# A change to a kernel

A Trainium2 kernel in Tile. Each change is traced through the code before it is run; then its result is given, and at the end why.

## The inputs

From the reference program:

~~~python
kernel_name = 'mk_decoder_postln_d4_seqx_r8_d1dc69'
~~~

The reference program's inputs, by name, type and shape:

~~~text
x: float32 [8, 128, 128]
ctx_1024: float32 [8, 128, 128]
mask_Bx1xSxS2_bk1: bool [8, 1, 128, 128]
L0_attn_Wk: float32 [128, 128]
L0_attn_Wv: float32 [128, 128]
L0_attn_Wr: float32 [128, 128]
L0_attn_time_decay: float32 [128]
L0_attn_time_first: float32 [128]
L0_xattn_gamma_media: float32 [128]
L0_xattn_beta_media: float32 [128]
L0_xattn_gamma_lat: float32 [128]
L0_xattn_beta_lat: float32 [128]
L0_xattn_Wq: float32 [128, 1024]
L0_xattn_bq: float32 [1024]
L0_xattn_Wkv: float32 [128, 2048]
L0_xattn_bkv: float32 [2048]
L0_xattn_Wo: float32 [1024, 128]
L0_xattn_bo: float32 [128]
L0_ffn_router_w: float32 [8, 128]
L0_ffn_w13: float32 [8, 128, 512]
L0_ffn_w2: float32 [8, 256, 128]
L1_attn_rot_w: float32 [3, 128]
L1_attn_scale: float32 [1]
L1_attn_bias: float32 []
L1_xattn_Wq: float32 [128, 128]
L1_xattn_bq: float32 [128]
L1_xattn_Wk: float32 [128, 128]
L1_xattn_bk: float32 [128]
L1_xattn_Wv: float32 [128, 128]
L1_xattn_bv: float32 [128]
L1_xattn_Wo: float32 [128, 128]
L1_xattn_bo: float32 [128]
L1_ffn_w_gate: float32 [384, 128]
L1_ffn_w_up: float32 [384, 128]
L1_ffn_w_down: float32 [128, 384]
L2_attn_mix_k: float32 [1, 1, 128]
L2_attn_mix_v: float32 [1, 1, 128]
L2_attn_mix_r: float32 [1, 1, 128]
L2_attn_W_key: float32 [128, 128]
L2_attn_W_value: float32 [128, 128]
L2_attn_W_receptance: float32 [128, 128]
L2_attn_W_output: float32 [128, 128]
L2_attn_time_decay: float32 [16]
L2_attn_time_first: float32 [16]
L2_xattn_wq: float32 [128, 128]
L2_xattn_bq: float32 [128]
L2_xattn_wk: float32 [128, 128]
L2_xattn_bk: float32 [128]
L2_xattn_wv: float32 [128, 128]
L2_xattn_bv: float32 [128]
L2_xattn_wo: float32 [128, 128]
L2_xattn_bo: float32 [128]
L2_ffn_ln1_w: float32 [128]
L2_ffn_ln2_w: float32 [128]
L2_ffn_wq: float32 [128, 128]
L2_ffn_wk: float32 [128, 64]
L2_ffn_wv: float32 [128, 64]
L2_ffn_wo: float32 [128, 128]
L2_ffn_router_w: float32 [128, 8]
L2_ffn_w_gate: float32 [8, 128, 448]
L2_ffn_w_up: float32 [8, 128, 448]
L2_ffn_w_down: float32 [8, 448, 128]
L3_attn_A_log: float32 [64]
L3_attn_WB: float32 [64, 128]
L3_attn_WC: float32 [128, 64]
L3_attn_D: float32 [128]
L3_attn_Wg: float32 [64, 128]
L3_attn_bg: float32 [64]
L3_attn_Wout: float32 [128, 128]
L3_attn_bout: float32 [128]
L3_attn_gamma: float32 [128]
L3_attn_beta: float32 [128]
L3_ffn_router_w: float32 [160, 128]
L3_ffn_expert_bias: float32 [160]
L3_ffn_w_gate: float32 [160, 64, 128]
L3_ffn_w_down: float32 [160, 128, 64]
L3_ffn_w_gate_shared: float32 [64, 128]
L3_ffn_w_down_shared: float32 [128, 64]
~~~

## The kernel

This version passes the check below. Parts that the changes do not touch are left out, as marked.

~~~python
from contextlib import ExitStack, nullcontext
import numpy as np
import concourse.bass as bass
import concourse.tile as tile
from concourse import bass_isa, mybir
from concourse._compat import with_exitstack
F32 = mybir.dt.float32
BF16 = mybir.dt.bfloat16
U8 = mybir.dt.uint8
U32 = mybir.dt.uint32
I32 = mybir.dt.int32
AF = mybir.ActivationFunctionType
ALU = mybir.AluOpType
AX = mybir.AxisListType
PSUM = bass.MemoryType.PSUM
DRAM = bass.MemoryType.DRAM
P = 128
B = 8
T = 128
D = 128
NT = B * T
NH = 16
HD = 8
FMAX = float(np.finfo(np.float32).max)
FMIN = float(np.finfo(np.float32).tiny)
ROUND = 12582912.0
MASKED = -3.0e38
SCALE0 = float(np.float32(P ** -0.5))
RSQRT8 = float(np.float32(1.0) / np.sqrt(np.float32(8.0)))
CONST = {}
# ... lines 31 to 37 stand in the diff
    ("causal", 128),
    ("cos", 128),
    ("sin", 128),
    ("tri", 64),
    ("tidx", 128),
    ("ones", 128),
    ("below", 80),
    ("index", 1),
):
    CONST[_name] = (_at, _at + _n)
    _at += _n
# ... lines 49 to 51 left out
for _name, _n in (
# ... lines 53 to 57 left out
    ("bq0", 8),
    ("bk0", 8),
    ("bv0", 8),
    ("rot_c", 3),
    ("rot_s", 3),
    ("scale1", 1),
    ("bias1", 1),
    ("bq1", 1),
    ("bk1", 1),
    ("bq2", 1),
    ("bk2", 1),
# ... lines 69 to 76 stand in the diff
    ("beta3", 1),
    ("a_log", 1),
    ("bg", 1),
):
    VEC[_name] = (_at, _at + _n)
    _at += _n
NVEC = _at
ROW = {}
_at = 0
for _name, _n in (
    ("bo0", 128),
# ... lines 88 to 93 left out
    ("bv2", 128),
    ("bo2", 128),
# ... lines 96 to 102 left out
SQUARE = [
    "L0k", "L0r", "L0v",
    "x1q", "x1k", "x1v", "x1o",
    "a2k", "a2v", "a2r", "a2o",
# ... lines 107 to 133 left out
UP_BY = ((mybir.EngineType.Pool, 0, 6), (mybir.EngineType.DVE, 6, 8))
DOWN_BY = (
    (mybir.EngineType.SP, 0, 3), (mybir.EngineType.Activation, 3, 6),
    (mybir.EngineType.Pool, 6, 7), (mybir.EngineType.DVE, 7, 8),
# ... lines 138 to 141 left out
def tile_decoder(
# ... lines 143 to 151 left out
    rows: bass.AP,
# ... lines 153 to 162 left out
):
# ... lines 164 to 166 left out
    work = ctx.enter_context(tc.tile_pool(name="work", bufs=3))
    small = ctx.enter_context(tc.tile_pool(name="small", bufs=6))
    before_l3 = ctx.enter_context(ExitStack())
    stream = before_l3.enter_context(tc.tile_pool(name="stream", bufs=5))
    mid = before_l3.enter_context(tc.tile_pool(name="mid", bufs=1))
    third = before_l3.enter_context(tc.tile_pool(name="third", bufs=1))
    ps_tr = ctx.enter_context(tc.tile_pool(name="ps_tr", bufs=2, space=PSUM))
    ps_out = ctx.enter_context(tc.tile_pool(name="ps_out", bufs=2, space=PSUM))
    banks = ctx.enter_context(ExitStack())
    def two_pools():
        nonlocal ps_mm, ps_sc
        ps_mm = banks.enter_context(tc.tile_pool(name="ps_mm", bufs=2, space=PSUM))
        ps_sc = banks.enter_context(tc.tile_pool(name="ps_sc", bufs=2, space=PSUM))
    ps_mm = ps_sc = None
    two_pools()
    dram = ctx.enter_context(tc.tile_pool(name="dram", bufs=1, space=DRAM))
    xT0 = state.tile([P, NT], F32, tag="xT", name="xT_in")
# ... lines 184 to 213 left out
    def cst(name):
        a, b = CONST[name]
        return const_sb[:, a:b]
    def vec(name, n=P, at=0, cols=1):
        a = VEC[name][0] + at
        return vec_sb[:n, a : a + cols]
# ... lines 220 to 222 left out
    def sq(name):
        return sq_sb[:, SQUARE.index(name), :]
# ... lines 225 to 245 left out
    def tile_of(pool, tag, shape=None, bufs=None):
        return pool.tile(shape or [P, NT], F32, tag=tag, name=tag, bufs=bufs)
    turn = [0]
    def copy(dst, src):
        turn[0] += 1
        if turn[0] % 2:
            nc.vector.tensor_copy(dst, src)
        else:
            nc.scalar.copy(dst, src)
    def mm(dst, lhsT, rhs, start=True, stop=True):
        nc.tensor.matmul(dst, lhsT, rhs, start=start, stop=stop)
    def half(ap, i):
        return ap[:, i * 512 : (i + 1) * 512]
    def tok(ap, b):
        return ap[:, b * T : (b + 1) * T]
    def spread(ap, n):
        return ap.unsqueeze(2).to_broadcast([ap.shape[0], ap.shape[1], n])
    def repeat(ap, n):
        return ap.unsqueeze(1).to_broadcast([ap.shape[0], n, ap.shape[1]])
    def project(lhsT, rhs, evac, m=P):
        for i in range(2):
            ps = ps_mm.tile([P, 512], F32, tag="mm", name="ps_proj")
            mm(ps[:m], lhsT, half(rhs, i))
            evac(i, ps[:m])
    def to_T(src, evac):
        ps = ps_tr.tile([P, 4, P], F32, tag="tr", name="ps_T")
# ... lines 272 to 280 left out
    def normed(dst, src):
        mv = small.tile([P, 4, 2], F32, tag="ln_mv", name="ln_mv")
        for i in range(4):
            st = small.tile([P, 6], F32, tag="ln_st", name="ln_st")
# ... lines 285 to 302 left out
    def biased(x, name, biases=None):
        xb = work.tile([P, B, D], F32, tag="xb", name="xb", bufs=1)
        nc.gpsimd.tensor_tensor(xb, x, repeat(row(name) if biases is None else biases, B), ALU.add)
        return xb
    class Finish:
        def __init__(self, resid, last=False, turned=True, of=None):
            self.resid, self.last, self.stats = resid, last, {}
            of = of or state
            self.x = of.tile([P, B, D], F32, tag="x", name="x_nat")
            self.xT = of.tile([P, NT], F32, tag="xT", name="x_T") if turned and not last else None
        def norm(self, i, delta, scale=None):
            part = slice(4 * i, 4 * i + 4)
            h = delta
            if self.resid is not None:
                h = work.tile([P, 4, D], F32, tag="fin_h", name="fin_h", bufs=2)
                if scale is None:
                    nc.vector.tensor_tensor(h, delta, self.resid[:, part, :], ALU.add)
                elif scale.shape[1] == 1:
                    nc.vector.scalar_tensor_tensor(h, delta, scale, self.resid[:, part, :], ALU.mult, ALU.add)
                else:
                    for j in range(4):
                        nc.vector.scalar_tensor_tensor(
                            h[:, j, :], delta[:, j, :], scale[:, j : j + 1], self.resid[:, 4 * i + j, :],
                            ALU.mult, ALU.add,
                        )
            self.stats[i] = normed(self.x[:, part, :], h)
            if self.last:
                nc.sync.dma_start(out=out[:, part, :], in_=self.x[:, part, :])
        def turn(self, i):
            if not self.last:
                to_T(
                    self.x[:, 4 * i : 4 * i + 4, :],
                    lambda ps: nc.scalar.copy(half(self.xT, i), ps.rearrange("p a b -> p (a b)")),
                )
    def finish(resid, delta, last=False):
        f = Finish(resid, last)
        for i in range(2):
            f.norm(i, delta(i))
            f.turn(i)
        return f.x, f.xT
    def mm_out(lhsT, rhs, i, n=P):
        ps = ps_out.tile([P, 4, D], F32, tag="out", name="ps_o")
        for j in range(4):
            mm(ps[:, j, :], tok(lhsT, 4 * i + j)[:n], rhs)
        return ps
    def softmax8(lg):
        n = lg.shape[1]
        def few(tag, shape):
            return small.tile(shape, F32, tag=f"{tag}{n}", name=tag, bufs=2)
# ... lines 352 to 364 left out
    def top2(xt, rw, eps, bs=range(B)):
        n = len(bs)
        def few(tag, shape, bufs=2):
            return small.tile(shape, F32, tag=f"{tag}{n}", name=tag, bufs=bufs)
# ... lines 369 to 372 left out
        shape = [P, n, 8, 8]
        other = pr.unsqueeze(2).to_broadcast(shape)
        own = pr.unsqueeze(3).to_broadcast(shape)
# ... lines 376 to 403 left out
    def attention16(pool, qT, kT, values, heads, hm, mask_of, done, between=None):
# ... lines 405 to 407 left out
        ps, pT, avs, o, sh = {}, {}, {}, {}, {}
        def scores(b):
# ... lines 410 to 416 left out
            for g in range(4):
                rows = slice(32 * g, 32 * g + 32)
# ... lines 419 to 502 left out
    quantT = mid.tile([P, 9, P], F32, name="quantT")
    def quantized_weights(pool):
        blocks = quant_sb.rearrange("p a (c k) -> p (a c) k", k=32)
        am = pool.tile([P, 36], F32, name="wq_am")
        nc.vector.tensor_reduce(am, blocks, AX.X, ALU.max, apply_absolute_value=True)
# ... lines 508 to 522 left out
    class FirstAttention:
        def __init__(self, pool, x, xT):
            self.xT = xT
            self.f = Finish(x, turned=False)
            w = tile_of(pool, "l0_w", [P, 1])
            nc.scalar.activation(w, vec("decay0"), AF.Exp)
            self.nw = tile_of(pool, "l0_nw", [P, 1])
            nc.vector.tensor_scalar_mul(self.nw, w, -1.0)
            self.r, self.s = tile_of(pool, "l0_r"), tile_of(pool, "l0_s")
        def inner(self, i):
            pr = ps_mm.tile([P, 512], F32, tag="mm", name="ps_proj")
            mm(pr, sq("L0r"), half(self.xT, i))
            nc.scalar.activation(half(self.r, i), pr, AF.Sigmoid)
            pk = ps_sc.tile([P, 512], F32, tag="sc", name="ps_k")
# ... lines 537 to 542 left out
        def outer(self, i):
            self.f.norm(i, mm_out(self.s, sq("L0v"), i))
# ... lines 545 to 555 left out
                ps = ps_mm.tile([P, 4, P], F32, tag="mm", name="ps_w")
# ... lines 557 to 565 left out
            ps = ps_sc.tile([P, 3, 8], F32, tag="sc", name="ps_b")
# ... lines 567 to 572 left out
            ps = ps_mm.tile([P, D], F32, tag="mm", name="ps_r")
# ... lines 574 to 587 left out
    class Rows:
        def __init__(self, src, i, stats=None):
            self.src, self.i, self.given = src, i, stats
            self.n = work.tile([P, 4, D], F32, tag="x0_n", name="x0_n", bufs=2)
            self.mv = small.tile([P, 4, 2], F32, tag="ln_mv", name="ln_mv")
        def stats(self, j):
            st = small.tile([P, 6], F32, tag="ln_st", name="ln_st")
# ... lines 595 to 618 left out
    class ContextAttention:
        def __init__(self, pool, x):
            self.pool = pool
            self.qs, self.pTs, self.oTs, self.sc, self.outs = {}, {}, {}, {}, {}
            self.xb = work.tile([P, B, D], F32, tag="xb", name="xb", bufs=1)
            self.x = x
            self.f = Finish(self.xb)
            self.cq = tile_of(pool, "x0_c", [P, B, 8], bufs=1)
        def biased(self, i):
            part = slice(4 * i, 4 * i + 4)
            nc.gpsimd.tensor_tensor(self.xb[:, part, :], self.x[:, part, :], repeat(row0, 4), ALU.add)
# ... lines 630 to 634 left out
        def queries(self, b):
            q = tile_of(self.pool, "x0_q", [P, 8, T])
            for g in range(2):
                ps = ps_mm.tile([P, 4, T], F32, tag="mm", name="ps_q")
                for j in range(4):
                    mm(ps[:, j, :], qk0[:, 4 * g + j, :], kvT[:, b, 1, :])
                four = slice(4 * g, 4 * g + 4)
                nc.vector.tensor_tensor(q[:, four, :], ps, spread(bias0[:, 0, four], T), ALU.add)
            self.qs[b] = q
        def scores(self, u):
            b, hp = divmod(u, 4)
            ps = ps_sc.tile([P, 2, 256], F32, tag="sc", name="ps_s")
# ... lines 647 to 682 left out
            po = ps_mm.tile([P, 4, T], F32, tag="mm", name="ps_oT")
# ... lines 684 to 714 left out
    class FirstExperts:
        def __init__(self, pool, x, xT):
            self.pool, self.xT, self.hT = pool, xT, {}
            self.f = Finish(x, of=third)
            self.acc = tile_of(pool, "e_acc", [P, B, D], bufs=1)
            nc.gpsimd.memset(self.acc, 0.0)
            self.w, self.loaded = {}, {}
# ... lines 722 to 733 left out
                pg = ps_mm.tile([P, 512], F32, tag="mm", name="ps_g")
                mm(pg, t[:, c * P : (c + 1) * P], half(self.xT, i))
                pu = ps_sc.tile([P, 512], F32, tag="sc", name="ps_u")
# ... lines 737 to 754 left out
        def norm(self, i):
            self.f.norm(i, self.acc[:, 4 * i : 4 * i + 4, :])
# ... lines 757 to 788 left out
            pg = ps_mm.tile([P, 512], F32, tag="mm", name="ps_g")
            mm(pg, gate, half(xt, i))
            pu = ps_sc.tile([P, 512], F32, tag="sc", name="ps_u")
# ... lines 792 to 803 left out
        with tc.manual_schedule(engines={mybir.EngineType.PE}):
# ... lines 805 to 824 left out
    class RotatedAttention:
        def __init__(self, pool, x, xT):
# ... lines 827 to 852 left out
        def project(self, i):
            for n, dst, engine in ((0, self.q, nc.scalar.copy), (1, self.k, nc.vector.tensor_copy)):
                ps = ps_out.tile([P, 512], F32, tag="out", name="ps_proj")
                mm(ps, self.rot[:, n, :], half(self.xT, i))
                dst[i] = tile_of(self.pool, f"l1_{n}", [P, 512], bufs=1)
                engine(dst[i], ps)
        def values(self, i):
            self.v[i] = tile_of(self.pool, "l1_v", [P, 4, D], bufs=1)
            nc.scalar.copy(self.v[i], mm_out(self.xT, self.rot[:, 2, :], i))
# ... lines 862 to 880 left out
        def outputs(self, i):
# ... lines 882 to 891 left out
            den, rd = (small.tile([P, 4], F32, tag="l1_" + t, name="l1_" + t) for t in ("den", "rd"))
# ... lines 893 to 896 left out
    class ContextAttention16:
        def __init__(self, pool, x, xT, pre, bq, bk, bv, bo, mask_of):
            self.pool, self.x, self.xT, self.pre, self.mask_of = pool, x, xT, pre, mask_of
            self.bq, self.bk, self.bv, self.bo = bq, bk, bv, bo
            self.qT, self.kT = tile_of(pool, "xa_q", bufs=1), tile_of(pool, "xa_k", bufs=1)
            self.xb = work.tile([P, B, D], F32, tag="xb", name="xb", bufs=1)
            self.f = Finish(self.xb)
        def biased(self, i):
            part = slice(4 * i, 4 * i + 4)
            nc.gpsimd.tensor_tensor(self.xb[:, part, :], self.x[:, part, :], repeat(row(self.bo), 4), ALU.add)
        def keys(self, i):
            ps = ps_out.tile([P, 512], F32, tag="out", name="ps_proj")
            mm(ps, sq(self.pre + "k"), half(ctxT_sb, i))
            nc.scalar.activation(half(self.kT, i), ps, AF.Identity, bias=vec(self.bk))
        def queries(self, i):
            ps = ps_out.tile([P, 512], F32, tag="out", name="ps_proj")
            mm(ps, sq(self.pre + "q"), half(self.xT, i))
            nc.vector.tensor_scalar(half(self.qT, i), ps, vec(self.bq), RSQRT8, ALU.add, ALU.mult)
        def values(self, i):
            ps = mm_out(ctxT_sb, sq(self.pre + "v"), i)
            bvs = row(self.bv).rearrange("p (h d) -> p h d", d=HD)
            for j in range(4):
                nc.vector.tensor_tensor(
                    vaug[j][:, :, 0:HD], ps[:, j, :].rearrange("p (h d) -> p h d", d=HD), bvs, ALU.add
                )
        def done(self, i, oT, step):
            if step == 0:
                self.f.norm(i, mm_out(oT, sq(self.pre + "o"), i))
            else:
                self.f.turn(i)
        def run(self, between=None):
            attention16(
                self.pool, self.qT, self.kT, self.values, lambda h: h, "hm4", self.mask_of, self.done, between
            )
    def first_layers(x, xT):
        with ExitStack() as open_:
            def pool_of(name, bufs, side=None):
                return open_.enter_context(tc.tile_pool(name=name, bufs=bufs, side=side))
            with tc.manual_schedule(engines={mybir.EngineType.PE}):
                with tc.tile_pool(name="l0a", bufs=1) as pool:
# ... lines 937 to 952 left out
                extra = {
# ... lines 954 to 964 left out
                    12: (lambda: fold("row"), lambda: x0.biased(0), lambda: x0.biased(1)),
                    20: (lambda: x0.f.turn(0),),
                }
                for u in range(4 * B + 3):
# ... lines 969 to 973 left out
                    for step in extra.get(u, ()):
                        step()
# ... lines 976 to 981 left out
                for k in range(4, 2 * E0 + 1):
# ... lines 983 to 985 left out
                    if k == 5:
                        x0.f.turn(1)
                    elif k == 6:
# ... lines 989 to 991 left out
                        with tc.tile_pool(name="wq", bufs=1) as pool:
# ... lines 993 to 995 left out
                    elif k == 8:
                        moe.norm(0)
                    elif k == 9:
                        moe.f.turn(0)
                    elif k == 10:
                        a1.project(0)
                        a1.values(0)
                    elif k == 11:
                        a1.scores(0)
                        x1 = ContextAttention16(
# ... lines 1006 to 1008 left out
                    elif k == 12:
                        a1.turned(0)
                        x1.keys(0)
                    elif k == 13:
                        a1.outputs(0)
                    elif k == 15:
                        a1.f.turn(0)
                        x1.biased(0)
                moe.norm(1)
                x1.queries(0)
                def between(b, at):
                    if b > 3:
                        return
                    for step in {
                        (0, 1): (lambda: x1.keys(1),),
                        (0, 2): (lambda: moe.f.turn(1), lambda: a1.project(1)),
                        (1, 0): (lambda: a1.values(1),),
                        (1, 1): (lambda: a1.scores(1),),
                        (2, 0): (lambda: a1.turned(1),),
                        (2, 1): (lambda: a1.outputs(1),),
                        (3, 1): (lambda: a1.f.turn(1), lambda: x1.queries(1), lambda: x1.biased(1)),
                    }.get((b, at), ()):
# ... lines 1031 to 1046 stand in the diff
        with tc.tile_pool(name="l1f", bufs=1) as pool:
            def one(tag):
                return tile_of(pool, tag, [P, 1])
            def wide(tag):
                return tile_of(pool, tag, [P, 3 * NT])
            def third(t, c):
                return t[:, c * NT : (c + 1) * NT]
            def sixth(t, k):
                return half(third(t, k // 2), k % 2)
            def largest(dst, src):
                nc.vector.tensor_reduce(dst, src, AX.X, ALU.max, apply_absolute_value=True)
            def over_all(tag, am):
                m, al = one(tag + "_m"), one(tag + "_al")
                nc.vector.tensor_reduce(m, am, AX.X, ALU.max)
                nc.gpsimd.partition_all_reduce(al, m, P, bass_isa.ReduceOp.max)
                return al
            def step_of(tag, al, unit):
                s, r = one(tag + "_s"), one(tag + "_r")
                if unit is None:
                    nc.vector.tensor_scalar(s, al, 1.0 / qmax, 1e-12, ALU.mult, ALU.max)
                    nc.vector.reciprocal(r, s)
                else:
                    nc.vector.tensor_scalar(s, al, per_q[unit], 1e-12, ALU.mult, ALU.max)
                    nc.vector.reciprocal(r, s)
                    nc.vector.tensor_tensor(r, r, units[unit], ALU.mult)
                return s, r
            units, per_q = {}, {}
            def unit(name, a, b):
                units[name], per_q[name] = one(name + "_u"), one(name + "_uq")
                nc.vector.tensor_tensor(units[name], a, b, ALU.mult)
                nc.vector.tensor_scalar_mul(per_q[name], units[name], 1.0 / qmax)
            def rounded(engine, dst, src, r):
                if engine is act:
                    nc.scalar.activation(dst, src, AF.Identity, bias=round_sb, scale=r)
                else:
                    nc.vector.tensor_scalar(dst, src, r, ROUND, ALU.mult, ALU.add)
# ... lines 1083 to 1086 left out
            xq, up, gate, sig = tile_of(pool, "qx"), wide("q_up"), wide("q_gate"), wide("q_sig")
            am = {n: tile_of(pool, n + "_am", [P, k]) for n, k in (("x", 2), ("g", 6), ("u", 6), ("p", 3), ("o", 3))}
            tiny = one("q_tiny")
            def project6(w0, n, dst, k):
                c, i = k % 3, k // 3
                ps = (ps_mm, ps_sc)[k % 2].tile([P, 512], F32, tag=("mm", "sc")[k % 2], name="ps_proj")
                mm(ps, quantT[:, w0 + c, :], half(xq, i))
                nc.scalar.copy(half(third(dst, c), i), ps)
                largest(am[n][:, k : k + 1], ps)
            def sigmoid(c):
                nc.scalar.activation(third(sig, c), third(gate, c), AF.Sigmoid, scale=s_g)
            def gated(c):
                t = third(sig, c)
                nc.vector.tensor_scalar(t, t, 65536.0, 65535.0, ALU.mult, ALU.min)
                nc.vector.tensor_scalar(t, t, 0.0, ROUND, ALU.max, ALU.add)
                times(t, t, third(gate, c))
                largest(am["p"][:, c : c + 1], t)
# ... lines 1104 to 1110 stand in the diff
                units["x"], per_q["x"] = s_x, one("x_uq")
                nc.vector.tensor_scalar_mul(per_q["x"], s_x, 1.0 / qmax)
                for k in range(6):
                    project6(0, "g", gate, k)
                    if k == 0:
                        nc.scalar.activation(tiny, s_x, AF.Sigmoid)
                al_g = over_all("g", am["g"])
                project6(3, "u", up, 0)
                project6(3, "u", up, 1)
                s_g, r_g = step_of("g", al_g, "x")
                for c in range(3):
                    rounded(dve, third(gate, c), third(gate, c), r_g)
                    whole(third(gate, c))
# ... lines 1124 to 1129 left out
                al_u = over_all("u", am["u"])
                gated(1)
                s_u, r_u = step_of("u", al_u, "x")
                unit("p", s_g, small_sb)
                for c in range(3):
                    rounded(act, third(up, c), third(up, c), r_u)
                    nc.scalar.activation(third(up, c), third(up, c), AF.Identity, bias=unround_sb)
                gated(2)
                al_p = over_all("p", am["p"])
                s_p, r_p = step_of("p", al_p, "p")
                unit("o", s_p, s_u)
                for c in range(3):
                    t = third(sig, c)
                    rounded(act if c else dve, t, t, r_p)
                    times(t, t, third(up, c))
                    largest(am["o"][:, c : c + 1], t)
                al_o = over_all("o", am["o"])
                nc.scalar.activation(tiny, eps5, AF.Sqrt)
                s_o, r_o = step_of("o", al_o, "o")
                for i in range(2):
                    t = sig.rearrange("p (c t) -> p c t", c=3)[:, :, 512 * i : 512 * i + 512]
# ... lines 1151 to 1233 stand in the diff
            def rms_T(pool, src, w, tag):
                dst = tile_of(pool, tag)
                for i in range(2):
                    n = tile_of(pool, "rms_n", [P, 4, D], bufs=2)
                    rms_normed(n, src[:, 4 * i : 4 * i + 4, :])
                    to_T(
                        n,
                        lambda ps: nc.scalar.activation(
                            half(dst, i), ps.rearrange("p a b -> p (a b)"), AF.Copy, scale=vec(w)
                        ),
                    )
                return dst
            with tc.tile_pool(name="l2at", bufs=1) as pool:
                hT = rms_T(pool, x, "ln1", "l2_hT")
                def turned(a, b, tag):
# ... lines 1249 to 1251 left out
                    project(
                        sq(b),
                        hT,
                        lambda i, ps: nc.vector.tensor_tensor(
                            view(half(sw, i)), view(ps), repeat(cst("sin"), 4), ALU.mult
                        ),
                    )
                    def rest(i, ps):
                        nc.vector.tensor_tensor(view(half(dst, i)), view(ps), repeat(cst("cos"), 4), ALU.mult)
                        nc.gpsimd.tensor_tensor(half(dst, i), half(dst, i), half(sw, i), ALU.add)
                    project(sq(a), hT, rest)
                    return dst
                qT, kT = turned("f2q", "f2qs", "l2_q"), turned("f2k", "f2ks", "l2_k")
                def values(i):
                    pv = ps_out.tile([P, 4, 64], F32, tag="out", name="ps_v")
                    for j in range(4):
                        mm(pv[:, j, :], tok(hT, 4 * i + j), msc("wv2"))
                    for j in range(4):
                        copy(vaug[j][:, 0:8, 0:HD], pv[:, j, :].rearrange("p (h d) -> p h d", d=HD))
                def done(i, oT, step):
                    if step == 0:
                        part = slice(4 * i, 4 * i + 4)
                        nc.vector.tensor_tensor(x2[:, part, :], mm_out(oT, sq("f2o"), i), x[:, part, :], ALU.add)
                attention16(pool, qT, kT, values, lambda h: h // 2, "hm4s", lambda b: causal_bf, done)
            with tc.tile_pool(name="l2m", bufs=2) as pool:
                hT = rms_T(keep, x2, "ln2", "l2_h2")
                xx = tile_of(pool, "l2_xx", [P, B, D], bufs=1)
                nc.gpsimd.tensor_tensor(xx, x, x2, ALU.add)
                return finish(xx, packed8(pool, hT, msc("rw2"), 0.0, w_moe2, M2, "w2_d"))
    def l3_attn(x, xT):
        S = 64
        xb = biased(x, "bout")
        with tc.tile_pool(name="l3a", bufs=1) as pool:
            a = tile_of(pool, "l3_A", [S, 1])
            nc.scalar.activation(a, vec("a_log", S), AF.Exp)
            g, u, st = (tile_of(pool, t, [S, NT]) for t in ("l3_g", "l3_u", "l3_st"))
            project(
                msc("wg3"),
                xT,
                lambda i, ps: nc.scalar.activation(half(g, i), ps, AF.Sigmoid, bias=vec("bg", S)),
                S,
            )
            project(
                msc("wb3"),
                xT,
                lambda i, ps: nc.vector.tensor_tensor(half(u, i), half(g, i), ps, ALU.mult),
                S,
            )
            for b in range(B):
                nc.vector.tensor_tensor_scan(
                    tok(st, b), a.to_broadcast([S, T]), tok(u, b), 0.0, ALU.mult, ALU.add
                )
            dx = tile_of(pool, "l3_dx", [P, B, D])
            nc.gpsimd.tensor_tensor(dx, x, repeat(row("d3"), B), ALU.mult)
# ... lines 1306 to 1324 left out
    def l3_xattn(x, xT):
        with tc.tile_pool(name="l3x", bufs=2) as pool:
            def delta(i):
                ps = ps_mm.tile([P, 4, T], F32, tag="mm", name="ps_h")
# ... lines 1329 to 1337 left out
    def l3_ffn(x, xT):
        pe, pool_, dve = mybir.EngineType.PE, mybir.EngineType.Pool, mybir.EngineType.DVE
        act, sp = mybir.EngineType.Activation, mybir.EngineType.SP
        with tc.tile_pool(name="l3f", bufs=2) as pool:
# ... lines 1342 to 1349 left out
            used = ps_mm.tile([H3, 2, B], F32, tag="mm", name="ps_used")
            hs = []
            def logits(bs):
                ps = ps_sc.tile([P, len(bs), E3], F32, tag="sc", name="ps_lg")
# ... lines 1354 to 1383 left out
                ps = ps_mm.tile([P, 512], F32, tag="mm", name="ps_proj")
# ... lines 1385 to 1395 left out
                ranks = ps_sc.tile([P, 2, 2, B], F32, tag="sc", name="ps_rank")
# ... lines 1397 to 1434 left out
            def round_of_items(k, shared):
# ... lines 1436 to 1445 left out
                lists = ps_sc.tile([1, pairs, 2], F32, tag="sc", name="ps_list")
# ... lines 1447 to 1455 left out
                    ps = ps_sc.tile([P, pairs, 2], F32, tag="sc", name="ps_comb")
# ... lines 1457 to 1466 left out
                def fetched(o):
# ... lines 1468 to 1479 left out
                    def put(e, dst, src):
                        if e is sp:
                            nc.sync.dma_start(out=dst, in_=src)
                        elif e is act:
                            nc.scalar.copy(dst, src)
                        elif e is dve:
                            nc.vector.tensor_copy(dst, src)
                        else:
                            nc.gpsimd.tensor_copy(dst, src)
                    for e, c, v in up_by:
                        put(e, wg[:, c : c + 1, :], w3[:, bass.ds(v, 1), 0, I3 * (c % 2) : I3 * (c % 2 + 1)])
                    for e, c, v in down_by:
                        rows_ = slice(I3 * (c % 2), I3 * (c % 2 + 1))
                        put(e, wd[rows_, c // 2 : c // 2 + 1, :], w3[rows_, bass.ds(v, 1), 1, :])
                    xis[o], wgs[o], wds[o] = xi, wg, wd
                def up(o):
                    ps = ps_mm.tile([P, 8, I3], F32, tag="mm", name="ps_g")
                    mm(ps, xis.pop(o), wgs.pop(o))
                    g = work.tile([P, 8, I3], F32, tag="fin_h", name="l3_g", bufs=2)
                    nc.scalar.activation(g, ps, AF.Silu)
                    gs[o] = g
                def weighted(o):
                    g = gs[o]
                    nc.vector.tensor_tensor(g, g, spread(comb[:, 8 * o : 8 * o + 8], I3), ALU.mult)
                def turned(o):
                    h = work.tile([P, 4, T], F32, tag="x0_n", name="l3_h", bufs=2)
                    to_T(gs.pop(o).rearrange("p (a j) i -> p a (j i)", j=2), lambda t: nc.scalar.copy(h, t))
                    hTs[o] = h
                def down(o):
                    po = ps_out.tile([P, D], F32, tag="out", name="ps_acc")
# ... lines 1510 to 1514 left out
                def step(o):
                    if 0 < o < N3:
                        up(o)
                    if o < N3:
                        weighted(o)
                    if o > 1:
                        down(o - 2)
                    if o + 2 < N3:
                        fetched(o + 2)
                    if 0 < o <= N3:
                        turned(o - 1)
# ... lines 1526 to 1534 left out
                for o in range(N3 - 2):
                    step(o)
                with tc.block() if shared else nullcontext():
                    if shared:
                        tc.mark_branch_hint_location("further", "LikelyTaken", engines=[dve, act, pe])
                    for o in range(N3 - 2, N3 + 2):
                        step(o)
            with tc.manual_schedule(engines={pe, pool_, dve, act, sp}):
# ... lines 1543 to 1547 left out
            with tc.If(total > N3, preferred_fallthrough_block=True, label="further"):
                with tc.manual_schedule(engines={pe, pool_, dve, act, sp}):
                    for k in range(1, -(-B * (H3 // 4) // N3)):
                        round_of_items(k, False)
            f = Finish(None, last=True)
            for i in range(2):
                f.norm(i, acc[:, 4 * i : 4 * i + 4, :])
            return f.x, f.xT
    def load_w3():
        pool = ctx.enter_context(tc.tile_pool(name="l3w", bufs=1))
        w = pool.tile([P, H3, 2, P], F32, name="w3")
        for c in range(0, H3, CH3):
            nc.sync.dma_start(out=w[:, c : c + CH3], in_=w_moe3[:, c : c + CH3])
# ... lines 1561 to 1567 stand in the diff
            w3 = load_w3()
def _constants():
    c = np.zeros((P, NCONST), np.float32)
    def put(name, a):
        lo, hi = CONST[name]
# ... lines 1573 to 1579 stand in the diff
    own = i[:, None] % 32 // HD == np.arange(4)[None, :]
    put("hm4", own)
    put("hm4s", own * RSQRT8)
    put("causal", np.where(i[None, :] <= i[:, None], 0.0, MASKED))
    inv = np.float32(1.0) / np.float32(10000.0) ** (np.arange(0, HD, 2, dtype=np.float32) / np.float32(HD))
    ang = (np.arange(T, dtype=np.float32)[:, None] * inv[None, :]).astype(np.float32)
    own = ang.T[i % 4]
    put("cos", np.cos(own))
    put("sin", np.where((i % HD < 4)[:, None], -np.sin(own), np.sin(own)))
    e = np.arange(8)
    put("tri", (e[None, :] < e[:, None]).reshape(1, 64))
    put("tidx", np.arange(T)[None, :])
    put("ones", 1.0)
    put("below", i[:, None] < np.arange(H3)[None, :])
    put("index", i[:, None])
    return c
def _packed(z):
    f = {}
    nat = lambda a: np.ascontiguousarray(a.transpose(1, 0, 2))
    chan = lambda a: np.ascontiguousarray(a.transpose(2, 0, 1).reshape(D, NT))
# ... lines 1600 to 1602 left out
    f["mask"] = np.ascontiguousarray(m.reshape(B, T, T).transpose(1, 0, 2))
    f["consts"] = _constants()
    v = np.zeros((P, NVEC), np.float32)
    def put(name, a):
        a = np.asarray(a)
        lo, hi = VEC[name]
        v[: a.shape[0], lo:hi] = a.reshape(a.shape[0], -1)
    rot = z["L1_attn_rot_w"].reshape(3, 64, 2)
    put("decay0", z["L0_attn_time_decay"])
    for n, k in (
        ("g_media", "L0_xattn_gamma_media"), ("b_media", "L0_xattn_beta_media"),
        ("g_lat", "L0_xattn_gamma_lat"), ("b_lat", "L0_xattn_beta_lat"),
        ("bq1", "L1_xattn_bq"), ("bk1", "L1_xattn_bk"), ("bq2", "L2_xattn_bq"), ("bk2", "L2_xattn_bk"),
        ("ln1", "L2_ffn_ln1_w"), ("ln2", "L2_ffn_ln2_w"),
        ("gamma3", "L3_attn_gamma"), ("beta3", "L3_attn_beta"), ("a_log", "L3_attn_A_log"), ("bg", "L3_attn_bg"),
    ):
        put(n, z[k])
    put("bq0", z["L0_xattn_bq"].reshape(8, P).T)
    put("bk0", z["L0_xattn_bkv"][:1024].reshape(8, P).T)
    put("bv0", z["L0_xattn_bkv"][1024:].reshape(8, P).T)
    put("rot_c", np.repeat(rot[:, :, 0], 2, axis=1).T)
    put("rot_s", np.repeat(rot[:, :, 1], 2, axis=1).T)
    put("scale1", np.broadcast_to(z["L1_attn_scale"].reshape(1), (P,)))
# ... lines 1626 to 1633 stand in the diff
            z["L0_xattn_bo"],
            z["L0_xattn_gamma_media"], z["L0_xattn_beta_media"], z["L0_xattn_gamma_lat"], z["L0_xattn_beta_lat"],
            z["L1_xattn_bv"], z["L1_xattn_bo"], z["L2_xattn_bv"], z["L2_xattn_bo"],
            z["L3_attn_bout"], z["L3_attn_D"], z["L3_ffn_expert_bias"],
        ]
    )
    c = np.arange(P)
    swap = c // HD * HD + (c % HD + 4) % HD
    rep = c // (2 * HD) * HD + c % HD
    repswap = c // (2 * HD) * HD + (c % HD + 4) % HD
    f["squares"] = np.ascontiguousarray(
        np.stack(
# ... lines 1646 to 1654 left out
            axis=1,
        )
    )
    g = np.zeros((P, NMISC), np.float32)
# ... lines 1659 to 1662 left out
    ):
        lo, hi = MISC[n]
        g[: a.shape[0], lo:hi] = a
    f["misc"] = g
    f["w_q0"] = np.ascontiguousarray(z["L0_xattn_Wq"].reshape(D, 8, P).transpose(2, 1, 0))
    f["w_kv0"] = np.ascontiguousarray(z["L0_xattn_Wkv"].reshape(D, 16, P).transpose(2, 1, 0))
    f["w_o0"] = np.ascontiguousarray(z["L0_xattn_Wo"].reshape(8, P, D).transpose(1, 0, 2))
    f["w_moe0"] = np.ascontiguousarray(
        np.concatenate(
            [
                z["L0_ffn_w13"].transpose(1, 0, 2),
                z["L0_ffn_w2"].reshape(E0, 2, P, D).transpose(2, 0, 1, 3).reshape(P, E0, 2 * D),
            ],
            axis=2,
        )
    )
    f["w_quant"] = np.ascontiguousarray(
        np.concatenate(
            [
                z["L1_ffn_w_gate"].reshape(3, P, D).transpose(1, 0, 2),
                z["L1_ffn_w_up"].reshape(3, P, D).transpose(1, 0, 2),
                z["L1_ffn_w_down"].reshape(D, 3, P),
            ],
            axis=1,
        )
    )
    def chunks(gate, up, down):
        parts = [a.transpose(1, 0, 2).reshape(D, -1, P) for a in (gate, up)]
        parts.append(down.reshape(-1, P, D).transpose(1, 0, 2))
        return np.ascontiguousarray(np.stack(parts, axis=2))
    f["w_moe2"] = chunks(z["L2_ffn_w_gate"], z["L2_ffn_w_up"], z["L2_ffn_w_down"])
    wg = z["L3_ffn_w_gate"].reshape(E3 * I3, D).T.reshape(D, H3, P)
    wd = z["L3_ffn_w_down"].transpose(0, 2, 1).reshape(H3, P, D).transpose(1, 0, 2)
    f["w_moe3"] = np.ascontiguousarray(np.stack([wg, wd], axis=2))
    return f
def kernel(**inputs):
# ... lines 1699 to 1703 left out
    for name, a in packed.items():
        a = np.ascontiguousarray(a)
        arrays[f"in_{name}_dram"] = a
        args.append(nc.dram_tensor(f"in_{name}_dram", a.shape, mybir.dt.from_np(a.dtype), kind="ExternalInput").ap())
# ... lines 1708 to 1712 left out
~~~

## The check

Each version is built for the chip and then run in the instruction-level simulator with its race detector on. The run must end, and the outputs must be finite and agree with the reference within bounds. A version can fail by a data race, a semaphore race, a deadlock, NaN or inf, wrong values, a read of memory that it has not written, or a refusal by the build. The simulator fills memory that was never written with NaN and refuses most reads of bytes that still belong to an earlier tile. Tile gives a tile its slot at its first write; tiles of one tag take their slots in the order in which the code first writes them, while other ready work may be reordered; a deadlock over slots is found when the kernel is built.

## Change 1, to the kernel above

~~~diff
--- before.py
+++ after.py
@@ -31,7 +31,9 @@
 _at = 0
 for _name, _n in (
     ("ident", 128),
-    ("bones", 128),
+    ("bones", 32),
+    ("heads", 128),
+    ("blocks", 4),
     ("jsign", 128),
     ("hm4", 4),
     ("hm4s", 4),
@@ -69,8 +71,8 @@
     ("mix_k", 1),
     ("mix_v", 1),
     ("mix_r", 1),
-    ("decay2", 1),
-    ("first2", 1),
+    ("decay2", 2),
+    ("first2", 2),
     ("ln1", 1),
     ("ln2", 1),
     ("gamma3", 1),
@@ -1031,16 +1033,7 @@
                         step()
                 x1.run(between)
             return x1.f.x, x1.f.xT
-    def l2_xattn(x, xT):
-        with tc.tile_pool(name="xax2", bufs=2) as pool:
-            a = ContextAttention16(pool, x, xT, "x2", "bq2", "bk2", "bv2", "bo2", lambda b: None)
-            for i in range(2):
-                a.biased(i)
-                a.keys(i)
-                a.queries(i)
-            a.run()
-            return a.f.x, a.f.xT
-    def l1_ffn(x, xT):
+    def l1_ffn(x, xT, decay):
         qmax = 32767.0
         pe, pool_ = mybir.EngineType.PE, mybir.EngineType.Pool
         dve, act = mybir.EngineType.DVE, mybir.EngineType.Activation
@@ -1104,7 +1097,11 @@
             with tc.manual_schedule(engines={pe, pool_, dve, act}):
                 for i in range(2):
                     largest(am["x"][:, i : i + 1], half(xT, i))
-                s_x, r_x = step_of("x", over_all("x", am["x"]), None)
+                decay.exponents()
+                al_x = over_all("x", am["x"])
+                decay.powers()
+                decay.weights()
+                s_x, r_x = step_of("x", al_x, None)
                 for i in range(2):
                     rounded(dve, half(xq, i), half(xT, i), r_x)
                     whole(half(xq, i))
@@ -1151,83 +1148,140 @@
                     rounded(act if i else dve, t, t, r_o)
                     whole(t)
             f = Finish(x)
-            for i in range(2):
-                ps = ps_out.tile([P, 4, D], F32, tag="out", name="ps_o")
-                for j in range(4):
-                    for c in range(3):
-                        mm(ps[:, j, :], tok(half(third(sig, c), i), j), quantT[:, 6 + c, :], c == 0, c == 2)
-                f.norm(i, ps, s_o)
-                f.turn(i)
-            return f.x, f.xT
-    def l2_attn(x, xT):
-        with tc.tile_pool(name="l2a", bufs=1) as pool:
-            def tl(tag):
-                return tile_of(pool, tag)
-            def v3(ap):
-                return ap.rearrange("p (b t) -> p b t", t=T)
-            la, eu, ew = (tile_of(pool, t, [P, 1]) for t in ("l2_la", "l2_eu", "l2_ew"))
-            nc.scalar.activation(la, vec("decay2"), AF.Exp)
+            with tc.manual_schedule(engines={pe}):
+                for i in range(2):
+                    ps = ps_out.tile([P, 4, D], F32, tag="out", name="ps_o")
+                    for j in range(4):
+                        for c in range(3):
+                            mm(ps[:, j, :], tok(half(third(sig, c), i), j), quantT[:, 6 + c, :], c == 0, c == 2)
+                    f.norm(i, ps, s_o)
+                f.turn(0)
+            return f
+    class Decay:
+        def __init__(self, pool):
+            self.la, self.eu, self.ew = (tile_of(pool, t, [P, 2]) for t in ("l2_la", "l2_eu", "l2_ew"))
+            self.apow, self.ranext = (tile_of(pool, t, [P, 2, T]) for t in ("l2_ap", "l2_ra"))
+            self.w = tile_of(pool, "l2_w", [P, 3, 2, P])
+            self.one, self.om = tile_of(pool, "l2_one", [P, 1]), tile_of(pool, "l2_om", [P, 3])
+        def exponents(self):
+            la = self.la
+            nc.scalar.activation(la, vec("decay2", cols=2), AF.Exp)
             nc.vector.tensor_scalar_mul(la, la, -1.0)
-            nc.scalar.activation(ew, la, AF.Exp)
-            nc.scalar.activation(eu, vec("first2"), AF.Exp)
-            apow, anext, ranext = (tile_of(pool, t, [P, T]) for t in ("l2_ap", "l2_an", "l2_ra"))
-            nc.scalar.activation(apow, cst("tidx"), AF.Exp, scale=la)
-            nc.vector.scalar_tensor_tensor(apow, apow, FMIN, apow, ALU.is_ge, ALU.mult)
-            nc.vector.tensor_scalar_mul(anext, apow, ew)
-            nc.vector.scalar_tensor_tensor(anext, anext, FMIN, anext, ALU.is_ge, ALU.mult)
-            nc.vector.reciprocal(ranext, anext)
-            prev = tl("l2_prev")
-            nc.gpsimd.memset(v3(prev)[:, :, 0:1], 0.0)
-            nc.gpsimd.tensor_copy(v3(prev)[:, :, 1:T], v3(xT)[:, :, 0 : T - 1])
-            def mixed(name):
-                om = small.tile([P, 1], F32, tag="l2_om", name="l2_om")
-                nc.vector.tensor_scalar(om, vec(name), -1.0, 1.0, ALU.mult, ALU.add)
-                m = tile_of(pool, "l2_m", bufs=2)
-                nc.scalar.activation(m, prev, AF.Copy, scale=om)
-                nc.vector.scalar_tensor_tensor(m, xT, vec(name), m, ALU.mult, ALU.add)
-                return m
-            ek, ekv, r = tl("l2_ek"), tl("l2_ekv"), tl("l2_r")
-            project(sq("a2k"), mixed("mix_k"), lambda i, ps: nc.scalar.activation(half(ek, i), ps, AF.Exp))
-            project(
-                sq("a2v"),
-                mixed("mix_v"),
-                lambda i, ps: nc.vector.tensor_tensor(half(ekv, i), half(ek, i), ps, ALU.mult),
+            nc.scalar.activation(self.ew, la, AF.Exp)
+            nc.scalar.activation(self.eu, vec("first2", cols=2), AF.Exp)
+            for k in range(2):
+                nc.scalar.activation(self.apow[:, k, :], cst("tidx"), AF.Exp, scale=la[:, k : k + 1])
+        def powers(self):
+            ap, an = self.apow, self.ranext
+            nc.vector.memset(self.one, 1.0)
+            nc.vector.scalar_tensor_tensor(ap, ap, FMIN, ap, ALU.is_ge, ALU.mult)
+            for k in range(2):
+                nc.vector.tensor_scalar_mul(an[:, k, :], ap[:, k, :], self.ew[:, k : k + 1])
+            nc.vector.scalar_tensor_tensor(an, an, FMIN, an, ALU.is_ge, ALU.mult)
+            nc.vector.reciprocal(an, an)
+        def weights(self):
+            for n, (w, mix) in enumerate((("a2k", "mix_k"), ("a2v", "mix_v"), ("a2r", "mix_r"))):
+                om = self.om[:, n : n + 1]
+                nc.gpsimd.tensor_scalar(om, vec(mix), -1.0, 1.0, ALU.mult, ALU.add)
+                nc.gpsimd.tensor_scalar_mul(self.w[:, n, 0, :], sq(w), vec(mix))
+                nc.gpsimd.tensor_scalar_mul(self.w[:, n, 1, :], sq(w), om)
+    class DecayAttention:
+        def __init__(self, pool, decay, x, xT):
+            self.pool, self.dec, self.xT = pool, decay, xT
+            self.f = Finish(x)
+            self.ek, self.ekv, self.r, self.rd = {}, {}, {}, {}
+        def tl(self, tag, n=4, dtype=F32, bufs=1):
+            return self.pool.tile([P, n, T], dtype, tag=f"{tag}{n}", name=tag, bufs=bufs)
+        def mixed(self, n, i):
+            ps = (ps_mm, ps_sc)[n % 2].tile([P, 4, T], F32, tag=("mm", "sc")[n % 2], name="ps_mix")
+            x = half(self.xT, i).rearrange("p (b t) -> p b t", t=T)
+            mm(ps, self.dec.w[:, n, 0, :], x, True, False)
+            mm(ps[:, :, 1:T], self.dec.w[:, n, 1, :], x[:, :, 0 : T - 1], False, True)
+            return ps
+        def keys(self, i):
+            self.ek[i] = self.tl("l2_ek", bufs=2)
+            nc.scalar.activation(self.ek[i], self.mixed(0, i), AF.Exp)
+        def values(self, i):
+            self.ekv[i] = self.tl("l2_ekv", bufs=2)
+            nc.vector.tensor_tensor(self.ekv[i], self.ek[i], self.mixed(1, i), ALU.mult)
+        def gates(self, i):
+            self.r[i] = self.tl("l2_r", bufs=2)
+            nc.scalar.activation(self.r[i], self.mixed(2, i), AF.Sigmoid)
+        def past(self, src, k):
+            n = src.shape[1]
+            f, cs, st = self.tl("l2_f", n), self.tl("l2_c", n), self.tl("l2_s", n, bufs=2)
+            ok = self.tl("l2_ok", n, U32)
+            nc.gpsimd.memset(cs[:, :, 0:1], 0.0)
+            nc.gpsimd.memset(st, 0.0)
+            nc.vector.tensor_tensor(f, src, repeat(self.dec.ranext[:, k, :], n), ALU.mult)
+            for b in range(n):
+                nc.vector.tensor_tensor_scan(
+                    cs[:, b, 1:T], self.dec.one.to_broadcast([P, T - 1]), f[:, b, 0 : T - 1],
+                    0.0, ALU.mult, ALU.add,
+                )
+            nc.vector.tensor_tensor(cs, cs, repeat(self.dec.apow[:, k, :], n), ALU.mult)
+            nc.vector.tensor_single_scalar(ok, cs, FMAX, ALU.is_le)
+            if k == 0:
+                nc.vector.tensor_scalar_max(cs, cs, -FMAX)
+            nc.vector.copy_predicated(st, ok, cs)
+            nc.vector.scalar_tensor_tensor(st, src, self.dec.eu[:, k : k + 1], st, ALU.mult, ALU.add)
+            return st
+        def denominators(self, i):
+            sk = ps_out.tile([P, 1, T], F32, tag="out", name="ps_sk")
+            for b in range(4):
+                mm(sk[32 * b : 32 * b + 32, 0, :], cst("bones"), self.ek[i][:, b, :])
+            den = self.past(sk, 1)
+            nc.vector.tensor_scalar_max(den, den, 1e-6)
+            rd = self.tl("l2_rd", 1)
+            nc.vector.reciprocal(rd, den)
+            self.rd[i] = work.tile([P, 4, T], F32, tag="x0_n", name="l2_rx", bufs=2)
+            nc.vector.tensor_tensor(
+                self.rd[i], rd.to_broadcast([P, 4, T]), spread(cst("blocks"), T), ALU.mult
             )
-            project(sq("a2r"), mixed("mix_r"), lambda i, ps: nc.scalar.activation(half(r, i), ps, AF.Sigmoid))
-            sk = tl("l2_sk")
-            project(cst("bones"), ek, lambda i, ps: nc.scalar.copy(half(sk, i), ps))
-            def past(src, tag):
-                f, cs, st = tl("l2_f"), tl(tag + "c"), tl(tag + "s")
-                nc.vector.tensor_tensor(v3(f), v3(src), repeat(ranext, B), ALU.mult)
-                nc.gpsimd.memset(v3(cs)[:, :, 0:1], 0.0)
-                for b in range(B):
-                    nc.vector.tensor_tensor_scan(
-                        tok(cs, b)[:, 1:T],
-                        one.to_broadcast([P, T - 1]),
-                        tok(f, b)[:, 0 : T - 1],
-                        0.0,
-                        ALU.mult,
-                        ALU.add,
-                    )
-                nc.vector.tensor_tensor(v3(cs), v3(cs), repeat(apow, B), ALU.mult)
-                ok = pool.tile([P, NT], U32, tag="l2_ok", name="l2_ok")
-                nc.vector.tensor_single_scalar(ok, cs, FMAX, ALU.is_le)
-                nc.vector.tensor_scalar_max(cs, cs, -FMAX)
-                nc.gpsimd.memset(st, 0.0)
-                nc.vector.copy_predicated(st, ok, cs)
-                return st
-            one = tile_of(pool, "l2_one", [P, 1])
-            nc.vector.memset(one, 1.0)
-            den = past(sk, "l2_b")
-            nc.vector.scalar_tensor_tensor(den, sk, eu, den, ALU.mult, ALU.add)
-            nc.vector.tensor_scalar_max(den, den, 1e-6)
-            rden = tl("l2_rd")
-            nc.vector.reciprocal(rden, den)
-            num = past(ekv, "l2_a")
-            nc.vector.scalar_tensor_tensor(num, ekv, eu, num, ALU.mult, ALU.add)
-            nc.gpsimd.tensor_tensor(rden, rden, r, ALU.mult)
-            nc.vector.tensor_tensor(num, num, rden, ALU.mult)
-            return finish(x, lambda i: mm_out(num, sq("a2o"), i))
+        def numerators(self, i):
+            self.ekv[i] = self.past(self.ekv[i], 0)
+        def quotients(self, i):
+            ps = ps_out.tile([P, 4, T], F32, tag="out", name="ps_rd")
+            mm(ps, cst("heads"), self.rd[i])
+            nc.vector.tensor_tensor(self.r[i], self.r[i], ps, ALU.mult)
+            nc.vector.tensor_tensor(self.ekv[i], self.ekv[i], self.r[i], ALU.mult)
+        def outer(self, i):
+            ps = ps_out.tile([P, 4, D], F32, tag="out", name="ps_o")
+            for j in range(4):
+                mm(ps[:, j, :], self.ekv[i][:, j, :], sq("a2o"))
+            self.f.norm(i, ps)
+    def second_attentions(f1, decay):
+        with tc.tile_pool(name="xax2", bufs=2) as xpool, tc.tile_pool(name="l2a", bufs=1) as pool:
+            with tc.manual_schedule(engines={mybir.EngineType.PE}):
+                a = DecayAttention(pool, decay, f1.x, f1.xT)
+                a.keys(0)
+                a.values(0)
+                a.denominators(0)
+                x2 = ContextAttention16(xpool, a.f.x, a.f.xT, "x2", "bq2", "bk2", "bv2", "bo2", lambda b: None)
+                x2.keys(0)
+                x2.keys(1)
+                f1.turn(1)
+                a.keys(1)
+                a.values(1)
+                a.gates(0)
+                a.gates(1)
+                a.numerators(0)
+                a.quotients(0)
+                a.outer(0)
+                a.denominators(1)
+                a.f.turn(0)
+                x2.biased(0)
+                x2.queries(0)
+                def between(b, at):
+                    for step in {
+                        (0, 1): (lambda: a.numerators(1), lambda: a.quotients(1)),
+                        (0, 2): (lambda: a.outer(1),),
+                        (2, 2): (lambda: a.f.turn(1),),
+                        (3, 1): (lambda: x2.queries(1), lambda: x2.biased(1)),
+                    }.get((b, at), ()):
+                        step()
+                x2.run(between)
+            return x2.f.x, x2.f.xT
     def l2_ffn(x, xT):
         with tc.tile_pool(name="l2x", bufs=1) as keep:
             x2 = tile_of(keep, "l2_x2", [P, B, D])
@@ -1561,7 +1615,10 @@
         return w
     w3 = None
     x, xT = first_layers(x0, xT0)
-    for layer in (l1_ffn, l2_attn, l2_xattn, l2_ffn, l3_attn, l3_xattn, l3_ffn):
+    with tc.tile_pool(name="l2p", bufs=1) as pool:
+        decay = Decay(pool)
+        x, xT = second_attentions(l1_ffn(x, xT, decay), decay)
+    for layer in (l2_ffn, l3_attn, l3_xattn, l3_ffn):
         x, xT = layer(x, xT)
         if layer is l2_ffn:
             before_l3.close()
@@ -1573,7 +1630,9 @@
         c[:, lo:hi] = a
     i = np.arange(P)
     put("ident", np.eye(P))
-    put("bones", i[:, None] // HD == i[None, :] // HD)
+    put("bones", i[:, None] // HD == np.arange(32)[None, :])
+    put("blocks", i[:, None] // 32 == np.arange(4)[None, :])
+    put("heads", i[:, None] % 32 == i[None, :] // HD)
     j = np.zeros((P, P))
     j[i, i ^ 1] = np.where(i % 2 == 0, 1.0, -1.0)
     put("jsign", j)
@@ -1626,8 +1685,10 @@
     put("bias1", np.broadcast_to(z["L1_attn_bias"].reshape(1), (P,)))
     for n in ("mix_k", "mix_v", "mix_r"):
         put(n, z["L2_attn_" + n].reshape(P))
-    put("decay2", np.repeat(z["L2_attn_time_decay"], HD))
-    put("first2", np.repeat(z["L2_attn_time_first"], HD))
+    for n, k in (("decay2", "L2_attn_time_decay"), ("first2", "L2_attn_time_first")):
+        own = np.full((4, 32), -20.0, np.float32)
+        own[:, :NH] = z[k]
+        put(n, np.stack([np.repeat(z[k], HD), own.reshape(P)], axis=1))
     f["vecs"] = v
     f["rows"] = np.concatenate(
         [
~~~

### Trace

1. Hunks in order.
- `CONST`: `bones` 128→32 columns, new `heads` (128) and `blocks` (4). `VEC`: `decay2`, `first2` get 2 columns.
- `l2_xattn` removed; `l1_ffn` takes `decay`.
- `decay.exponents/powers/weights` inserted in the manual schedule of `l1_ffn`.
- End of `l1_ffn`: both norms, only `f.turn(0)`, returns `f`. `l2_attn` becomes `Decay` (pool `l2p`), `DecayAttention` (pool `l2a`; PSUM tags `mm`, `sc`, `out`; `work` tag `x0_n`) and `second_attentions` (pool `xax2`).
- Main loop: `l2p` encloses both layers.
- Host: new `bones`, `blocks`, `heads`; column 1 of `decay2`/`first2` is a per-head layout padded with -20.

2. Accumulation in `mixed`. `ps` is [128,4,128] fp32, 2 KiB, one bank. The first `mm(..., True, False)` covers 512 columns on 128 partitions. The Trainium skill, "PSUM — Partial Sum Buffer", says such a first matmul clears the bank's written-bits and sets them where it writes. The second matmul without start therefore adds onto columns 1..127 of each batch. Column t receives w·mix·x[t] + w·(1−mix)·x[t−1], and column 0 only the first term, as the old `prev` with a zeroed column gave. `mix` is per input channel, the partition of `sq(w)`, so scaling the weight rows is the same product. The values agree.

3. Operand shape of that second matmul. The output `ps[:, :, 1:T]` is [128,4,127], starting 4 bytes into the bank, fp32 element-aligned, with innermost runs of 127. The moving operand is [128,4,127], 508 columns, under 512. The pair rule for odd runs concerns 1- and 2-byte elements, as in transposes, not this fp32 matmul. Whether the builder limits an fp32 matmul with odd runs or this start, the Trainium skill does not say. This stays an open build risk.

4. `denominators`. `cst("bones")` is [128,32], K=128, M=32; columns 0..15 select heads, 16..31 are zero. Trips: b=0 writes partitions 0..31, b=1 32..63, b=3 96..127, each with start. The same PSUM page gives the cleared region as bank × quadrants written, so the four do not disturb each other, and nothing accumulates. The Trainium skill, "TensorE: Matmul & The Clock Gate", allows column tiles at 0/32/64/96. Its remark on a quadrant 3 bug concerns the XBUS table, and it also reports a 4×4 tiling measured. All 128 partitions × 128 columns of `sk` are written before `past` reads them. These are column tiles, not row tiles, so one bank is permitted.

5. Layout of column 1. `own[:, :NH] = z[k]`, flattened, gives partition 32b+h the value of head h, matching `sk`. Pad partitions: la = −exp(−20) ≈ −2e-9, ew ≈ 1, apow ≈ 1, ranext ≈ 1, src = 0. Then cs = 0, st = 0, den = 1e-6, rd = 1e6, all finite. `rd[i][p,b,t] = rd[p,t]·(p//32==b)`. `heads[p,c] = (p%32 == c//8)`, and c//8 ≤ 15, so pad rows are multiplied by zero. The product gives `ps[c,b,t] = rd[32b + c//8, t]`, the reciprocal for head c//8 and batch b. Is `rd` ever inf, making 0·inf? `den` ≥ 1e-6 bounds it at 1e6.

6. Overflow in `past`. `ranext` may be inf where `an` was flushed to 0, so cs may be inf or NaN, as in the removed code. `ok = cs <= FMAX` is false for NaN and +inf, and `copy_predicated` leaves the memset 0 in `st`. The clamp `tensor_scalar_max(cs, cs, -FMAX)` is dropped for k=1: there src is a sum of exponentials, non-negative, times non-negative factors, so −inf cannot arise. If `den` reached +inf, rd = 0, still finite. Closed by the sign of `sk`.

7. Operands. `f = src·ranext` and the final `scalar_tensor_tensor(st, src, eu, st)` each have one PSUM tensor input, on VectorE. In `past` and `weights` GpSimd writes `cs`, `st`, `om`, `w`, all SBUF. Two-input VectorE instructions all start at partition 0. `om`, written and read by GpSimd instructions, stays on the same partition, and Tile tracks that dependency. `self.one` is set in `powers`, before any scan. `cs[:, :, 0:1]` is memset at each `past`, columns 1..127 come from the scans.

8. Who writes the xT halves? `keys(0)`, `values(0)`, `gates(0)` read half 0, written by `f.turn(0)`. `keys(1)` follows `f1.turn(1)`. `x2.queries(0)` follows `a.f.turn(0)`, `x2.biased(0)` follows `a.outer(0)`. For half 1 the order is (0,1), (0,2), (2,2), (3,1): outer, turn, then queries and biased, before batch 4 by the keys' numbers. When `attention16` first reads half 1 of `qT` lies in left-out lines.

9. Slots of `state`, tags `x` and `xT`. Order of first writes for `x`: f1.x, a.f.x at `outer(0)`, x2.f.x at `done(0,…,0)`, after batch 3. At `outer(0)` f1.x is still needed by `outer(1)`, so two are live; the old `finish(x, …)` also wrote the new x while half 1 of the residual was unread, so two slots exist. x2.f.x needs the slot of f1.x, whose last read is `outer(1)` at (0,2), earlier in program order. For `xT`: the last read of f1.xT is `gates(1)`, before a.f.xT is written; x2.f.xT comes later with a.f.xT possibly live. Two slots suffice. f1.xT half 0 is written after the readers of the incoming xT.

10. PSUM tag `out`, two slots. Order: ps_o0, ps_o1, sk0, keys0, keys1, ps_rd0, ps_o(0), sk1, queries0, values. sk0 is held until the last instruction of `past`, which depends on `eu`, `st` and earlier VectorE work only. keys0 takes the slot of ps_o1, freed by `f.norm(1)`; keys1 waits for sk0 or keys0, whichever is freed first, and the readers of both precede it. Every tile's readers are traced before the tile two later is written, so no cycle forms in the fixed PE order. `mm` and `sc` tiles in `mixed` are each read by the next instruction.

11. SBUF tags in `l2a`. `l2_ek4`, `l2_ekv4`, `l2_r4`: two tiles, two slots. `l2_s4`: two numerators, two slots. `l2_s1`: two, two slots. `l2_f4`, `l2_c4`, `l2_ok4` with one slot: readers finish inside `past`. `l2_rd1` is read at once. `x0_n` has bufs=2, shape [P,4,128]; rd[0] and rd[1] fit, and whether `attention16` uses that tag is left out. `xb` with one slot is first written at `biased(0)`, after the earlier user ended.

12. Space per partition. `l2a`: 6×2 KiB + 3×2 + 2×2 + about 3 = 25 KiB, against roughly 60 KiB for the old pool, but now live beside `xax2`. `l2p`: 3 KiB + 2 KiB + small tiles, about 5.3 KiB, live during `l1f`, which holds about 40 KiB. The totals of the other pools are left out, so no full sum can be formed.

13. Weighing. No race, unwritten read, slot cycle or wrong value follows from the printed lines. The remaining risks are build refusals: the offset matmul of step 3 and SBUF space. The riskiest new access is `mm(ps[:, :, 1:T], …, False, True)`, closed numerically by the preceding `mm(ps, …, True, False)` over the whole bank. The forecast is a pass.

Verdict before the run: it passes the check (chance of passing: 66 in 100).

### Result

The version passed the check. It also gave the right result on a Trainium2 chip.

## Why change 1 passed

A near version failed with a data race:

~~~text
PsumBankConflict: PSUM bank conflict (core 0): PE WRITE(ps_rd_3416) and the earlier PE WRITE(ps_rd_3416) both use PSUM bank 2, partitions 0-31, and nothing orders them: the earlier instruction is PE instruction #1181 and engine PE is only synchronized with PE instructions through #1174. PSUM collision: two Tensor Engine matmuls from different row tiles (stationary operands at SBUF partitions 0 and 32, tiling mode 32x128) write the same PSUM bank quadrant (partitions 0-127 and 0-127) without ordering. The PE array runs different row tiles of one tiling mode concurrently; on trn2 this is NRT error 1004 (PSUM_COLLISION) at 4 or more fp32 columns per matmul and silently wrong sums at 1-2 columns [cut]
~~~

From that version to this one:

~~~diff
--- before.py
+++ after.py
@@ -34,4 +34,5 @@
     ("bones", 32),
     ("heads", 128),
+    ("blocks", 4),
     ("jsign", 128),
     ("hm4", 4),
@@ -1232,13 +1233,15 @@
             den = self.past(sk, 1)
             nc.vector.tensor_scalar_max(den, den, 1e-6)
-            self.rd[i] = self.tl("l2_rd", 1, bufs=2)
-            nc.vector.reciprocal(self.rd[i], den)
+            rd = self.tl("l2_rd", 1)
+            nc.vector.reciprocal(rd, den)
+            self.rd[i] = work.tile([P, 4, T], F32, tag="x0_n", name="l2_rx", bufs=2)
+            nc.vector.tensor_tensor(
+                self.rd[i], rd.to_broadcast([P, 4, T]), spread(cst("blocks"), T), ALU.mult
+            )
         def numerators(self, i):
             self.ekv[i] = self.past(self.ekv[i], 0)
         def quotients(self, i):
             ps = ps_out.tile([P, 4, T], F32, tag="out", name="ps_rd")
-            for b in range(4):
-                rows = slice(32 * b, 32 * b + 32)
-                mm(ps[:, b, :], cst("heads")[rows], self.rd[i][rows, 0, :])
+            mm(ps, cst("heads"), self.rd[i])
             nc.vector.tensor_tensor(self.r[i], self.r[i], ps, ALU.mult)
             nc.vector.tensor_tensor(self.ekv[i], self.ekv[i], self.r[i], ALU.mult)
@@ -1629,4 +1632,5 @@
     put("ident", np.eye(P))
     put("bones", i[:, None] // HD == np.arange(32)[None, :])
+    put("blocks", i[:, None] // 32 == np.arange(4)[None, :])
     put("heads", i[:, None] % 32 == i[None, :] // HD)
     j = np.zeros((P, P))
~~~

The most fragile place is `quotients`, which spreads the per-head reciprocals from the partition layout 32b+h back to 128 channels in one PSUM bank: `ps` is [128,4,128] fp32, 2 KiB. The near version did this with four matmuls, `mm(ps[:, b, :], cst("heads")[rows], self.rd[i][rows, 0, :])`, each contracting 32 rows starting at SBUF partitions 0, 32, 64, 96. These are different row tiles, and each writes all 128 partitions of the same bank. The message names such a pair: two PE writes of `ps_rd_3416` in bank 2, stationary operands at partitions 0 and 32, unordered.

The rule comes from the message and agrees with the Trainium skill, "PSUM — Partial Sum Buffer": row tiles must not write one bank quadrant together. At 128 columns per matmul that means error 1004 on a chip (not run for the near version).

This version issues one full-height matmul, `mm(ps, cst("heads"), self.rd[i])`, 512 columns. The batch is selected beforehand by multiplying `rd` with `spread(cst("blocks"), T)`, so rows of other batches contribute zero; `tensor_scalar_max(den, den, 1e-6)` keeps `rd` finite for that product.

The four matmuls into `sk` remain safe: they contract all 128 rows and write disjoint quadrants, `sk[32 * b : 32 * b + 32, 0, :]`.

The trace in hindsight. Steps 4 and 5 decided it: step 4 applied the row-tile against column-tile rule to `sk`, and step 5 verified the `blocks` and `heads` product. The trace never noted that the single matmul in `quotients` is what avoids a row-tile collision, and step 13 ranked the offset matmul riskiest instead. The result settles the doubts of step 3 (runs of 127 at a 4-byte offset) and step 12 (SBUF space): the kernel built and ran correctly on a chip. Steps 8, 11 and 12 leaned on left-out lines, step 9 inferred the slot count of `state`, and the 60 KiB of step 12 was a rough estimate.

To carry over. When several matmuls fill one PSUM bank, check where their operands start in SBUF: slices at different 32-partition rows, of one tiling mode and with nothing ordering them, that write the same output quadrants collide, while full-height matmuls into disjoint output quadrants do not. A 0/1 mask on the moving operand lets one full-height matmul do the selection, provided the masked values are finite.
